# A change to a kernel

A Trainium2 kernel in raw Bass. Each change is traced through the code before it is run; then its result is given, and at the end why.

## The inputs

From the reference program:

~~~python
kernel_name = 'mk_decoder_postln_d1_seqx_r4_9ecaa2'
~~~

The reference program's inputs, by name, type and shape:

~~~text
x: float32 [4, 1024, 256]
ctx_1024: float32 [4, 77, 256]
mask_BxS2_if0: int32 [4, 77]
L0_attn_wq: float32 [1024, 256]
L0_attn_bq: float32 [1024]
L0_attn_wk: float32 [1024, 256]
L0_attn_bk: float32 [1024]
L0_attn_wv: float32 [1024, 256]
L0_attn_bv: float32 [1024]
L0_attn_wo: float32 [256, 1024]
L0_attn_bo: float32 [256]
L0_xattn_Wk: float32 [256, 256]
L0_xattn_bk: float32 [256]
L0_xattn_Wv: float32 [256, 256]
L0_xattn_bv: float32 [256]
L0_xattn_Wq: float32 [256, 256]
L0_xattn_bq: float32 [256]
L0_xattn_Woff: float32 [80, 256]
L0_xattn_boff: float32 [80]
L0_xattn_Wo: float32 [256, 256]
L0_xattn_bo: float32 [256]
L0_ffn_clip_x: float32 [1]
L0_ffn_clip_down: float32 [1]
L0_ffn_w_gate: float32 [704, 256]
L0_ffn_w_up: float32 [704, 256]
L0_ffn_w_down: float32 [256, 704]
~~~

## The kernel

This version passes the check below. Parts that the changes do not touch are left out, as marked.

~~~python
import concourse.bass as bass
from dataclasses import dataclass
import numpy as np
from concourse import mybir
from contextlib import ExitStack
F32 = mybir.dt.float32
F32R = mybir.dt.float32r
BF16 = mybir.dt.bfloat16
ALU = mybir.AluOpType
ACT = mybir.ActivationFunctionType
AX = mybir.AxisListType
B, S, E = 4, 1024, 256
H, D = 16, 64
P = 128
HALF = D // 2
GH = P // HALF
NG = H // GH
GROUPS = B * NG
KT = E // P
TT = S // P
BANK = 512
GC = GH * D
CT = GC // P
PAIRS = 2 * GROUPS
# ... lines 25 to 41 stand in the diff
X_PIECES = 2 * KT
RAW = 3
PBUF = 4
# ... lines 45 to 49 left out
def chunk_parts(c):
    parts, col = [], 0
    for qt, hf in CHUNKS[c]:
        width = min(BANK, (qt + 1) * P - hf * BANK)
# ... lines 54 to 56 left out
def causal_corners(c):
    return [(col + width) // P - 1 for qt, hf, col, width in chunk_parts(c) if (qt + 1) * P <= (hf + 1) * BANK]
# ... lines 59 to 71 stand in the diff
                    order.append(("out", i - 1, u))
                if kind != "out" and i + 1 < GROUPS:
# ... lines 74 to 79 stand in the diff
    return order + [("out", GROUPS - 1, u) for u in range(OUT_UNITS)]
# ... lines 81 to 90 stand in the diff
def attention(nc, dram, y, psum):
    ctx = ExitStack()
    with ctx:
        def sb(name, shape, dt=F32):
            return ctx.enter_context(nc.sbuf_tensor(name, shape, dt))
        def sem(name):
            return ctx.enter_context(nc.semaphore(name))
        wqk_hi, wqk_lo = (sb(f"wqk_{part}", [P, KT, 4 * P], F32R) for part in ("high", "low"))
        wv_hi, wv_lo = (sb(f"wv_{part}", [P, KT, GC], F32R) for part in ("high", "low"))
        xT_hi, xT_lo = (sb(f"xT_{part}", [P, KT, S], F32R) for part in ("high", "low"))
# ... lines 101 to 107 stand in the diff
        later = sb("later", [P, P], BF16)
# ... lines 109 to 115 stand in the diff
        chunks = [sb(f"chunks{n}", [P, 2, BANK], BF16) for n in range(MBUF)]
        maxes = sb("maxes", [P, 2, TT + TT // 2])
        maxa, maxb = maxes[:, :, 0:TT], maxes[:, :, TT:]
        negz = sb("negmax", [P, 2, TT, D], BF16)
        bias = [sb(f"bias{n}", [P, S], BF16) for n in range(2)]
# ... lines 121 to 123 left out
        osum = [sb(f"osum{n}", [P, S]) for n in range(2)]
        dcol = sb("dcol", [P, 2, TT])
        rcol = sb("rcol", [P, 2, TT])
        rows_dram = nc.dram_tensor("inverse_rows", (2, 2, S), F32).ap()
        rden = sb("rden", [P, S])
# ... lines 129 to 134 stand in the diff
        a_power = sb("a_power", [P, TT])
        ring = [psum[:, 2 * n:2 * n + 2, :] for n in range(SLOTS)]
# ... lines 137 to 140 left out
        s_top = sem("first_operands_loaded")
        s_y = sem("y_loaded")
# ... lines 143 to 149 stand in the diff
        s_ops = [sem("operands_loaded_even"), sem("operands_loaded_odd")]
# ... lines 151 to 156 stand in the diff
        s_vals = sem("values_ready")
        s_m = sem("max_scores")
# ... lines 159 to 168 left out
        s_pv = sem("pv_done")
# ... lines 170 to 187 left out
        order = slot_order()
        place = {use: k for k, use in enumerate(order)}
        pieces = {use: k for k, use in enumerate(split_order())}
        def slot(kind, n, u):
            return ring[place[kind, n, u] % SLOTS]
        def wait_slot(pe, kind, n, u):
            k = place[kind, n, u] - SLOTS
            if k < 0:
                return
            kind, n, u = order[k]
            if kind == "s":
                pe.wait_ge(s_exp, NU * n + u + 1)
            elif kind == "max":
                pe.wait_ge(s_mcopy, NCH * n + u + 1)
# ... lines 202 to 208 stand in the diff
                pe.wait_ge(s_res, OUT_UNITS * n + u + 1)
            else:
                pe.wait_ge(s_drow, n + 1)
# ... lines 212 to 216 left out
        def _(sp):
            def load_piece(kind, n, piece):
                k = pieces[kind, n, piece] - X_PIECES
                if k >= RAW:
                    sp.wait_ge(s_split, X_PIECES + k - RAW + 1)
                dst = raw[k % RAW][:, :]
                if kind == "qk":
                    src = dram["wqk"][n % NG][:, piece, :]
                elif kind == "v":
                    src, dst = dram["wv"][n % NG], dst.rearrange("p (k c) -> p k c", k=KT)
# ... lines 227 to 236 stand in the diff
                        dst = ops[p][D * hh + HALF * eo:D * hh + HALF * (eo + 1), :, tokens].bitcast(F32)
                        src = turned[D * p + HALF * hh:D * p + HALF * (hh + 1), eo, :, tokens]
                        sp.dma_start(dst, src).then_inc(loaded, 16)
            def spread_inverses(n):
# ... lines 241 to 245 left out
                for hh, rows in enumerate(HEADS):
                    sp.dma_start(rden[rows, :], rows_dram[n % 2, hh].partition_broadcast(D)).then_inc(s_rden, 16)
            sp.dma_start(wqk, dram["wqk"][0]).then_inc(s_wqk, 16)
            sp.dma_start(bqk[:, :, :], dram["bqk"].rearrange("g p c -> p g c")).then_inc(s_bqk, 16)
            for hf, tokens in enumerate(HALVES):
# ... lines 251 to 257 stand in the diff
            sp.wait_ge(s_rot, TURNS * 2)
            stack(0, HALVES[0], s_top)
            sp.wait_ge(s_rot, TURNS * QK_UNITS)
            stack(0, HALVES[1], s_ops[0])
            for kt in range(KT):
                load_piece("qk", 1, kt)
            sp.dma_start(y[:, :, :], dram["x"].rearrange("b (t p) e -> p (b t) e", p=P)).then_inc(s_y, 16)
            for i in range(GROUPS):
                n = 2 * i
# ... lines 267 to 282 stand in the diff
                    stack(0, ALL, s_ops[0])
                if i:
                    sp.wait_ge(s_out, OUT_UNITS * i)
# ... lines 286 to 292 stand in the diff
        def _(pe):
            def project_qk(i, u):
                if u == 0:
# ... lines 296 to 302 stand in the diff
                tok = slice(hf * BANK, (hf + 1) * BANK)
                if i == 0:
                    pe.wait_ge(s_first[hf], 16)
                for eo in range(2):
                    c = (2 * qk + eo) * P
# ... lines 308 to 318 left out
                last.then_inc(s_qk_done, 1)
            def project_v(i, u):
                if u == 0:
                    if i == 0:
                        pe.wait_ge(s_wv, 16)
                    else:
                        pe.wait_ge(s_split, pieces["v", i, 0] + 1)
                wait_slot(pe, "v", i, u)
                dst = slot("v", i, u)
                for t in range(TT // 2):
                    tok = slice((u * TT // 2 + t) * P, (u * TT // 2 + t + 1) * P)
# ... lines 330 to 339 left out
                last.then_inc(s_v_done, 1)
            def project_out(i, u):
# ... lines 342 to 346 left out
                for t in range(TT // 2):
                    tok = (u * TT // 2 + t) * P
# ... lines 349 to 353 left out
            def max_chunk(n, c):
                p = n % 2
                if n == 0 and c == 0:
                    pe.wait_ge(s_top, 16 * STACK_DMAS)
                if c == (2 if n == 0 else 0):
                    pe.wait_ge(s_ops[p], 16 * STACK_DMAS * (n // 2 + 1))
                wait_slot(pe, "max", n, c)
                dst = slot("max", n, c)
                for qt, hf, col, width in chunk_parts(c):
                    for hh, rows in enumerate(HEADS):
                        last = nc.tensor.matmul(dst[:, hh, col:col + width], ops[p][rows, 0, qt * P:(qt + 1) * P],
                                                ops[p][rows, 1, hf * BANK:hf * BANK + width], start=True, stop=True)
                last.then_inc(s_m, 1)
            def max_row(n):
                pe.wait_ge(s_neg, n + 1)
                wait_slot(pe, "row", n, 0)
                dst = slot("row", n, 0)
                for qt in range(TT):
                    hf, c = divmod(qt * P, BANK)
                    for hh, rows in enumerate(HEADS):
# ... lines 374 to 379 stand in the diff
                kt, hf, a, width = span(u)
                for hh, rows in enumerate(HEADS):
# ... lines 382 to 390 left out
            def weigh(n, u):
                i, p = divmod(n, 2)
                kt, hf, a, width = span(u)
                pe.wait_ge(s_exp, NU * n + u + 1)
# ... lines 395 to 398 left out
                if p == 0 and u == 0:
                    pe.wait_ge(s_vals, V_UNITS * (i + 1))
# ... lines 401 to 404 left out
                last.then_inc(s_pv, 1)
            def sums(n):
                pe.wait_ge(s_acc, NU * (n + 1))
# ... lines 408 to 414 left out
            for u in range(QK_UNITS):
                project_qk(0, u)
            for u in range(V_UNITS):
                project_v(0, u)
            pe.wait_ge(s_const, 16 * 3)
# ... lines 420 to 425 stand in the diff
                for m in range(STEPS):
                    scores(n, 2 * m)
# ... lines 428 to 433 left out
                        weigh(n, 2 * m - 2)
                        weigh(n, 2 * m - 1)
# ... lines 436 to 442 stand in the diff
                        kind, u = FULL_AT[p][m]
                        if kind == "out" and i:
                            project_out(i - 1, u)
                        if kind == "qk" and i + 1 < GROUPS:
                            project_qk(i + 1, u)
                        if kind == "v" and i + 1 < GROUPS:
# ... lines 449 to 454 stand in the diff
            weigh(PAIRS - 1, NU - 1)
            sums(PAIRS - 1)
            for u in range(OUT_UNITS):
                project_out(GROUPS - 1, u)
        @block.scalar
        def _(act):
            nc.scalar.preload_act_table(ACT.Exp)
            def copy_row(n):
                act.wait_ge(s_row, n + 1)
                nc.scalar.activation(bias[n % 2][:, :], slot("row", n, 0).rearrange("p h n -> p (h n)"), ACT.Copy)\
                  .then_inc(s_bias, 1)
            def copy_chunk(n, c):
                k = NCH * n + c
                act.wait_ge(s_m, k + 1)
# ... lines 469 to 474 stand in the diff
                if k >= PBUF:
                    act.wait_ge(s_pv, k + 1 - PBUF)
                    act.wait_ge(s_acc, k + 1 - PBUF)
                kt, hf, a, width = span(u)
                nc.scalar.activation(probs[u % PBUF][:, :, 0:width], slot("s", n, u)[:, :, 0:width], ACT.Exp,
                                     scale=1.0 / D ** 0.5).then_inc(s_exp, 1)
            def copy_out(n, hf):
                act.wait_ge(s_pv, NU * n + (4 if hf == 0 else NU))
                if n >= 2:
                    act.wait_ge(s_norm, n - 1)
                nc.scalar.activation(osum[n % 2][:, hf * BANK:(hf + 1) * BANK], obank[:, hf, :], ACT.Copy).then_inc(s_oc, 1)
            def spread_sums(n):
                act.wait_ge(s_den, n + 1)
                act.wait_ge(s_norm, n)
                nc.scalar.activation(drow[:, :], slot("den", n, 0).rearrange("p h n -> p (h n)"), ACT.Copy)\
                  .then_inc(s_drow, 1)
                act.wait_ge(s_drow, n + 1)
                act.wait_ge(s_rcol, n)
# ... lines 493 to 512 stand in the diff
                        copy_row(n + 1)
            copy_out(PAIRS - 1, 1)
            spread_sums(PAIRS - 1)
        @block.vector
        def _(dve):
            V = nc.vector
            def rotate(i, u):
# ... lines 520 to 530 stand in the diff
                    for p in range(2):
# ... lines 532 to 543 stand in the diff
                V.tensor_copy(hi, src).then_inc(s_high, 1)
                dve.wait_ge(s_high, k + 1)
                V.tensor_tensor(lo, src, hi.bitcast(F32), ALU.subtract).then_inc(s_split, 1)
            def loaded(k):
                r = k - X_PIECES
                dve.wait_ge(s_raw[r % RAW], 16 * (r // RAW + 1))
                return raw[r % RAW][:, :]
            def split_x(b, piece):
# ... lines 552 to 558 stand in the diff
                dve.wait_ge(s_qk_done, QK_UNITS * i)
                split(loaded(k), wqk_hi[:, kt, :], wqk_lo[:, kt, :], k)
            def split_v(i):
                k = pieces["v", i, 0]
# ... lines 563 to 578 stand in the diff
                src = chunks[k % MBUF]
                parts = chunk_parts(c)
                corners = causal_corners(c)
                if corners:
                    blocks = src[:, :, :].rearrange("p h (k q) -> p h k q", q=P)
                    step = corners[1] - corners[0] if len(corners) == 2 else 1
                    block = blocks[:, :, corners[0]:corners[-1] + 1:step, :]
                    mask = later[:, :].unsqueeze(1).unsqueeze(1).broadcast_to([P, 2, len(corners), P])
                    V.tensor_tensor(block, block, mask, ALU.add).then_inc(s_mmask, 1)
                    dve.wait_ge(s_mmask, len(MASKED) * n + MASKED.index(c) + 1)
                if parts[0][3] == parts[-1][3]:
                    place_of = [qt + TT // 2 * hf for qt, hf, col, width in parts]
                    step = place_of[-1] - place_of[0] if len(parts) == 2 else 1
                    width = parts[0][3]
                    V.reduce_max(maxes[:, :, place_of[0]:place_of[-1] + 1:step],
                                 src[:, :, 0:len(parts) * width].rearrange("p h (k q) -> p h k q", q=width),
                                 AX.X).then_inc(s_mread, PARTS)
                else:
                    for qt, hf, col, width in parts:
                        V.reduce_max(maxes[:, :, qt + TT // 2 * hf], src[:, :, col:col + width], AX.X)\
                         .then_inc(s_mread, PARTS // len(parts))
            def negate(n):
                dve.wait_ge(s_mread, PARTS * NCH * (n + 1))
# ... lines 602 to 604 left out
                V.tensor_scalar(negz[:, :, :, 0], maxa[:, :, :], -1.0, None, ALU.mult).then_inc(s_neg, 1)
# ... lines 606 to 609 left out
            def normalise(n):
# ... lines 611 to 615 left out
                V.tensor_tensor(ctxT[:, p, :], osum[p][:, :], rden[:, :], ALU.mult).then_inc(s_norm, 1)
            def residual(i, u):
                b = i // NG
# ... lines 619 to 624 stand in the diff
                dve.wait_ge(s_out, OUT_UNITS * i + u + 1)
                if i:
                    dve.wait_ge(s_res, OUT_UNITS * (i - 1) + u + 1)
                V.tensor_tensor(dst, dst, slot("out", i, u).rearrange("p h (t e) -> p (h t) e", e=E), ALU.add)\
                 .then_inc(s_res, 1)
            def row_statistics(b, half):
                dve.wait_ge(s_res, OUT_UNITS * NG * (b + 1))
# ... lines 632 to 638 left out
            def normalise_rows(b, half):
                dve.wait_ge(s_astd, b + 1)
                for t in range(4 * half, 4 * half + 4):
                    ins = V.tensor_scalar(y[:, b * TT + t, :], y[:, b * TT + t, :], a_mv[:, t, 0:1], a_rstd[:, t:t + 1],
                                          ALU.subtract, ALU.mult)
# ... lines 644 to 657 stand in the diff
                for m in range(STEPS):
                    if n + 1 < PAIRS:
                        for c in CHUNKS_AT[m]:
                            maximum(n + 1, c)
                    if m == LAST_CHUNKS and n + 1 < PAIRS:
                        negate(n + 1)
# ... lines 664 to 692 stand in the diff
                    if m == 4 and n:
                        normalise(n - 1)
            invert(PAIRS - 1)
            normalise(PAIRS - 1)
# ... lines 697 to 699 left out
        def _(pool):
            G = nc.gpsimd
            def mask_probs(n, u):
                pool.wait_ge(s_exp, NU * n + u + 1)
# ... lines 704 to 706 left out
            def add_probs(n, u):
# ... lines 708 to 713 left out
                if u == 0 and n == 0:
                    pool.wait_ge(s_split, X_PIECES)
# ... lines 716 to 718 left out
                src = probs[u % PBUF][:, :, 0:width]
                if kt == 0:
                    G.tensor_copy(dst, src).then_inc(s_acc, 1)
                else:
                    pool.wait_ge(s_acc, k)
                    G.tensor_tensor(dst, dst, src, ALU.add).then_inc(s_acc, 1)
            def deviations(b):
# ... lines 726 to 728 left out
                G.tensor_scalar(a_rstd[:, :], a_mv[:, :, 1], EPS, None, ALU.add).then_inc(s_adev, 1)
                pool.wait_ge(s_adev, b + 1)
                G.tensor_tensor(a_rstd[:, :], a_rstd[:, :], a_power[:, :], ALU.pow).then_inc(s_astd, 1)
            def turn(i, u):
                m = QK_UNITS * i + u
# ... lines 734 to 741 stand in the diff
            G.memset(first[:, :], 0.0).then_inc(s_set, 1)
            pool.wait_ge(s_set, 4)
            G.memset(first[0:1, :], 1.0).then_inc(s_set, 1)
            pool.wait_ge(s_set, 5)
            G.memset(first[D:D + 1, :], 1.0).then_inc(s_set, 1)
            pool.wait_ge(s_set, 6)
            for u in range(QK_UNITS):
                turn(0, u)
# ... lines 750 to 764 stand in the diff
NK = 5
# ... lines 766 to 769 left out
PIECES = 3
# ... lines 771 to 777 left out
Q = P // 4
# ... lines 779 to 782 left out
FIRST_UNITS = [("x1T", 0), ("x1T", 1), ("fold", 0), ("off", 0), ("kv", 0), ("q", 0), ("q", 1), ("i0", 0)]
# ... lines 784 to 790 left out
        kind, i = EARLIER_AT[h, u]
        return kind, b - 1, i
    if b + 1 < XB and (h, u) in LATER_AT:
        kind, i = LATER_AT[h, u]
        return kind, b + 1, i
    return None
def sample_order():
    order = [(kind, 0, i) for kind, i in FIRST_UNITS]
# ... lines 799 to 820 left out
    def sb(name, shape, dt=F32):
        return ctx.enter_context(nc.sbuf_tensor(name, shape, dt))
# ... lines 823 to 828 left out
        self.eng, self.sem, self.base, self.n = eng, sem, base, 0
# ... lines 830 to 839 left out
def cross_attention(nc, dram, y, psum, hidden):
    ctx = ExitStack()
    with ctx:
        def sb(name, shape, dt=F32):
            return ctx.enter_context(nc.sbuf_tensor(name, shape, dt))
        def sem(name):
            return ctx.enter_context(nc.semaphore(name))
# ... lines 847 to 849 left out
        wo = sb("xwo", [P, KT, E])
# ... lines 851 to 865 left out
        ctxT = sb("xctxT", [P, 2, KT, P])
# ... lines 867 to 877 left out
        pieces = [[piece_sets[m][:, n, :, :, :] for n in range(PIECES)] for m in range(2)]
# ... lines 879 to 962 left out
        order = sample_order()
# ... lines 964 to 967 left out
        def slot(kind, b, i):
            return sam[place[kind, b, i] % 2]
# ... lines 970 to 972 left out
        def _(sp):
            sp.dma_start(ident[:], dram["identf"]).then_inc(s_ident, 16)
            for dst, src in ((wqn, "xwqn"), (woff, "xwoff"), (bq_col, "bq_col")):
                sp.dma_start(dst[:], dram[src]).then_inc(s_fin, 16)
# ... lines 977 to 1004 left out
        def _(pe):
            def wait_slot(kind, b, i):
                k = place[kind, b, i] - 2
                if k < 0:
                    return
                kind, b, i = order[k]
                if kind == "s":
                    pe.wait_ge(s_vc, UNITS * b + i + 1)
                elif kind == "x1T":
                    pe.wait_ge(s_x1Tc, KT * b + i + 1)
                elif kind == "kv":
                    pe.wait_ge(s_kvr, b + 1)
                elif kind == "fold":
                    pe.wait_ge(s_foldc, 1)
                    pe.wait_ge(s_foldb, 1)
                elif kind == "off":
                    pe.wait_ge(s_offr, b + 1)
                elif kind == "q":
                    pe.wait_ge(s_qc, 2 * b + i + 1)
                elif kind == "i0":
                    pe.wait_ge(s_i0T, b + 1)
                elif kind == "cT":
                    pe.wait_ge(s_c2T, KT * b + i + 1)
                else:
                    pe.wait_ge(s_done, 2 * b + i + 1)
            def broadcast(n, k):
# ... lines 1031 to 1037 left out
                for hf in range(2):
                    row = Q * (2 * hf + hp % 2)
# ... lines 1040 to 1042 left out
            def sample(n, u):
# ... lines 1044 to 1050 left out
                for t in range(2):
                    tok = (2 * u + t) * P
# ... lines 1053 to 1101 left out
            def project_q(b, hf):
# ... lines 1103 to 1105 left out
                for t in range(TT // 2):
                    tok = (hf * TT // 2 + t) * P
# ... lines 1108 to 1131 left out
            def project_out(b, hf):
# ... lines 1133 to 1135 left out
                for t in range(TT // 2):
                    tok = (hf * TT // 2 + t) * P
# ... lines 1138 to 1179 left out
            T = nc.tensor
# ... lines 1181 to 1286 left out
        def _(dve):
# ... lines 1288 to 1330 left out
            def scale_kv(b):
                dve.wait_ge(s_kv, b + 1)
                dve.wait_ge(s_pieces, b)
                src = slot("kv", b, 0)
# ... lines 1335 to 1351 left out
            def read_off(b):
                dve.wait_ge(s_off, b + 1)
                src = slot("off", b, 0)
# ... lines 1355 to 1535 left out
        def _(pool):
            G = nc.gpsimd
# ... lines 1538 to 1555 left out
            def split_kv(b):
# ... lines 1557 to 1564 left out
                for p in range(PIECES):
                    piece = pieces[b % 2][p][:, :, :, :].rearrange("p h c d -> p (h c d)")
# ... lines 1567 to 1607 left out
TOK = BANK
# ... lines 1609 to 1612 left out
HALF_TOK = TOK // 2
# ... lines 1614 to 1623 left out
def feed_forward(nc, dram, out, y, psum, hidden):
    ctx = ExitStack()
    with ctx:
        def sb(name, shape, dt=F32):
            return ctx.enter_context(nc.sbuf_tensor(name, shape, dt))
        def sem(name):
            return ctx.enter_context(nc.semaphore(name))
# ... lines 1631 to 1725 left out
        def _(pe):
            T = nc.tensor
# ... lines 1728 to 1761 left out
            def project_down(m):
# ... lines 1763 to 1767 left out
                for t in range(2):
                    dst = psum[:, m % DOWN_BANKS, t * E:(t + 1) * E]
                    tok = slice(t * P, (t + 1) * P)
# ... lines 1771 to 1788 left out
        def _(act):
# ... lines 1790 to 1808 left out
            def h_scaled(m):
# ... lines 1810 to 1812 left out
                tok = slice(c * TOK + off * HALF_TOK, c * TOK + (off + 1) * HALF_TOK)
# ... lines 1814 to 1818 left out
            def normalised(m):
# ... lines 1820 to 1822 left out
                for t in range(2):
                    ins = A.activation(res[m % 2][:, t, :], z[m % ZBUF][:, t, :], ACT.Identity,
                                       bias=shift[m % 2][:, t:t + 1], scale=rstd[m % 2][:, t:t + 1])
# ... lines 1826 to 1848 left out
        def _(dve):
# ... lines 1850 to 1869 left out
            def multiply_up(j):
                it = tiles[j][1]
                dve.wait_ge(s_silu, j + 1)
                V.scalar_tensor_tensor(out=h_tile(j), in0=psum[:, 2 * (j % SLOTS_F) + 1, :], scalar=winv[1][:, it:it + 1],
                                       in1=silu[j % SILUS][:, :], op0=ALU.mult, op1=ALU.mult).then_inc(s_hv, 1)
# ... lines 1875 to 1887 left out
            def scale_down(m):
# ... lines 1889 to 1891 left out
                V.tensor_tensor(z[m % ZBUF][:, :, :], psum[:, m % DOWN_BANKS, :].rearrange("p (t e) -> p t e", e=E),
                                dtab[:, :].unsqueeze(1).broadcast_to([P, 2, E]), ALU.mult).then_inc(s_z, 1)
# ... lines 1894 to 1909 left out
            for n in range(2):
                V.tensor_scalar(winv[n][:, :], wscale[n][:, :], ascale[:, 0:1], None, ALU.mult).then_inc(s_scale, 1)
# ... lines 1912 to 1939 left out
        def _(pool):
            G = nc.gpsimd
# ... lines 1942 to 1946 left out
            def multiply_up(j):
                n = own(j) - 1
                pool.wait_ge(s_up, n + 1)
                G.tensor_tensor(h_tile(j), silu[j % SILUS][:, :], up[n % 2][:, :], ALU.mult).then_inc(s_hp, 1)
            def add_residual(m):
                zt = z[m % ZBUF][:, :, :]
                pool.wait_ge(s_z, m + 1)
                G.tensor_tensor(zt, zt, y[:, token_tiles(m), :], ALU.add).then_inc(s_za, 1)
            def deviations(m):
# ... lines 1956 to 1958 left out
                G.tensor_scalar(rstd[m % 2][:, :], mv[m % 2][:, :, 1], EPS, None, ALU.add).then_inc(s_dev, 1)
                G.tensor_scalar(shift[m % 2][:, :], mv[m % 2][:, :, 0], -1.0, None, ALU.mult).then_inc(s_neg, 1)
                pool.wait_ge(s_dev, 2 * m + 1)
                G.tensor_tensor(rstd[m % 2][:, :], rstd[m % 2][:, :], power[:, :], ALU.pow).then_inc(s_dev, 1)
                pool.wait_ge(s_dev, 2 * m + 2)
                pool.wait_ge(s_neg, m + 2)
                G.tensor_tensor(shift[m % 2][:, :], shift[m % 2][:, :], rstd[m % 2][:, :], ALU.mult).then_inc(s_var, 1)
            G.memset(power[:, :], -0.5).then_inc(s_neg, 1)
# ... lines 1967 to 1987 left out
def rope_tables():
    B, S, E, H, D, P = 4, 1024, 256, 16, 64, 128
# ... lines 1990 to 1994 left out
def lay_attention(x, wq, bq, wk, bk, wv, bv, wo):
# ... lines 1996 to 1998 left out
    o["xT"] = c(x.transpose(0, 2, 1).reshape(4, 2, 128, 1024).transpose(0, 2, 1, 3))
    def eo(w):
        return w.reshape(4, 4, 32, 2, -1).transpose(0, 3, 1, 2, 4).reshape(4, 2, 128, -1)
    q, k = eo(wq), eo(wk)
    w = np.concatenate([q, k], 1)
# ... lines 2004 to 2010 stand in the diff
    o["ident"] = np.eye(128).astype(bf)
# ... lines 2012 to 2014 left out
def lay_cross_attention(ctx, mask, attn_bo, Wk, bk, Wv, bv, Wq, bq, Woff, boff, Wo, bo):
# ... lines 2016 to 2034 left out
    for row in range(0, 128, 32):
# ... lines 2036 to 2048 left out
def kernel(**inputs):
# ... lines 2050 to 2060 left out
    dram = {n: nc.dram_tensor("in_" + n, v.shape, mybir.dt.from_np(v.dtype), kind="ExternalInput").ap()
# ... lines 2062 to 2066 left out
~~~

## The check

Each version is built for the chip and then run in the instruction-level simulator with its race detector on. The run must end, and the outputs must be finite and agree with the reference within bounds. A version can fail by a data race, a semaphore race, a deadlock, NaN or inf, wrong values, a read of memory that it has not written, or a refusal by the build. The simulator fills memory that was never written with NaN and refuses most reads of bytes that still belong to an earlier tile.

## Change 1, to the kernel above

~~~diff
--- before.py
+++ after.py
@@ -25,17 +25,18 @@
 UNITS_S = [(kt, hf) for hf in range(2) for kt in range(TT) if kt * P < (hf + 1) * BANK]
 NU = len(UNITS_S)
 DIAGONAL = [u for u, (kt, hf) in enumerate(UNITS_S) if kt * P >= hf * BANK]
-CHUNKS = [[(0, 0), (2, 0)], [(3, 0)], [(1, 0), (5, 1)], [(4, 0)], [(5, 0)], [(6, 0)], [(7, 0)], [(4, 1), (6, 1)], [(7, 1)]]
+CHUNKS = [[(0, 0), (2, 0)], [(3, 0)], [(1, 0), (5, 1)], [(4, 1), (6, 1)], [(7, 1)], [(4, 0)], [(5, 0)], [(6, 0)], [(7, 0)]]
 NCH = len(CHUNKS)
 PARTS = 2
 STEPS = NU // 2
-CHUNKS_AT = [range(0, 0), range(0, 3), range(3, 5), range(5, 7), range(7, 9), range(0, 0)]
+CHUNKS_AT = [range(0, 0), range(0, 2), range(2, 4), range(4, 6), range(6, 9), range(0, 0)]
 LAST_CHUNKS = max(m for m in range(STEPS) if len(CHUNKS_AT[m]))
 QK_UNITS = 4
 V_UNITS = 2
 OUT_UNITS = 2
-FULL_AT = [[None, ("qk", 0), ("qk", 1), ("qk", 2), ("qk", 3), None],
-           [("out", 0), ("out", 1), ("v", 0), ("v", 1), None, None]]
+FULL_AT = [[("qk", 0), ("qk", 1), None, None, ("qk", 2), ("qk", 3)],
+           [("out", 0), ("out", 1), None, None, ("v", 0), ("v", 1)]]
+CHUNKS_LAST = 1
 TERMS = 4
 TURNS = 2
 MBUF = 3
@@ -59,13 +60,14 @@
 MASKED = [c for c in range(NCH) if causal_corners(c)]
 def slot_order():
     order = [("qk", 0, u) for u in range(QK_UNITS)] + [("v", 0, u) for u in range(V_UNITS)]
-    order += [("max", 0, c) for c in range(NCH)] + [("row", 0, 0)]
+    order += [("max", 0, c) for c in range(NCH)] + [("bias", 0, 0), ("row", 0, 0)]
     for n in range(PAIRS):
         i, p = divmod(n, 2)
         for m in range(STEPS):
+            chunks = [("max", n + 1, c) for c in CHUNKS_AT[m]] if n + 1 < PAIRS else []
             order += [("s", n, 2 * m), ("s", n, 2 * m + 1)]
-            if n + 1 < PAIRS:
-                order += [("max", n + 1, c) for c in CHUNKS_AT[m]]
+            if m != CHUNKS_LAST:
+                order += chunks
             if FULL_AT[p][m]:
                 kind, u = FULL_AT[p][m]
                 if kind == "out" and i:
@@ -74,6 +76,8 @@
                     order.append((kind, i + 1, u))
             if m == 1 and n:
                 order.append(("den", n - 1, 0))
+            if m == CHUNKS_LAST:
+                order += chunks
             if m == STEPS - 1 and n + 1 < PAIRS:
                 order.append(("row", n + 1, 0))
     order.append(("den", PAIRS - 1, 0))
@@ -81,10 +85,10 @@
 def split_order():
     order = [("x", 0, piece) for piece in range(X_PIECES)] + [("qk", 1, kt) for kt in range(KT)]
     for i in range(GROUPS):
+        if i + 2 < GROUPS:
+            order += [("qk", i + 2, kt) for kt in range(KT)]
         if i + 1 < GROUPS:
             order.append(("v", i + 1, 0))
-        if i + 2 < GROUPS:
-            order += [("qk", i + 2, kt) for kt in range(KT)]
         if i % NG == 2 and i // NG + 1 < B:
             order += [("x", i // NG + 1, piece) for piece in range(X_PIECES)]
     return order
@@ -101,7 +105,7 @@
         raw = [sb(f"raw{n}", [P, BANK]) for n in range(RAW)]
         wo = sb("wo", [P, CT, E])
         bqk = sb("bqk", [P, NG, 4])
-        bv = sb("bv", [P, GC])
+        bvT = sb("bv_columns", [P, NG * CT])
         rot = sb("rot", [P, 4, S])
         cosE, sinE, cosO, sinO = (rot[:, n, :] for n in range(4))
         ident = sb("ident", [P, P], BF16)
@@ -109,7 +113,7 @@
         first = sb("first_rows", [P, P], BF16)
         ones = sb("ones", [P, D])
         turned = sb("turned", [P, 2, 2, S])
-        crossed = [sb(f"crossed{n}", [P, 2, BANK]) for n in range(2)]
+        staged = [sb(f"staged{n}", [P, 2, BANK]) for n in range(2)]
         ops = [sb(f"operands{n}", [P, 2, S], F32R) for n in range(2)]
         probs = [sb(f"probs{n}", [P, 2, BANK]) for n in range(PBUF)]
         vals = [sb(f"vals{n}", [P, TT, GH, D]) for n in range(2)]
@@ -129,6 +133,8 @@
         drow = rden
         ctxT = sb("ctxT", [P, CT, S])
         out_bias = sb("out_bias", [P, E])
+        wo_all = ctxT[:, :, :].rearrange("p a (b e) -> p (a b) e", e=E)
+        bv_rep = osum[0][:, :].rearrange("p (k c) -> p k c", c=P)
         a_stats = sb("a_stats", [P, TT, 6])
         a_mv = sb("a_mv", [P, TT, 2])
         a_rstd = sb("a_rstd", [P, TT])
@@ -143,7 +149,10 @@
         s_wqk = sem("first_wqk_loaded")
         s_wv = sem("first_wv_loaded")
         s_bqk = sem("bqk_loaded")
-        s_bv = sem("bv_loaded")
+        s_bv = sem("value_bias_loaded")
+        s_bvr = sem("value_bias_spread")
+        s_ob = sem("value_bias_projected")
+        s_obs = sem("output_bias_ready")
         s_raw = [sem(f"raw_piece_loaded{n}") for n in range(RAW)]
         s_wo = sem("wo_loaded")
         s_set = sem("constants_set")
@@ -151,6 +160,7 @@
         s_high = sem("high_parts")
         s_split = sem("pieces_split")
         s_qk_done = sem("qk_projected")
+        s_stage = sem("projections_staged")
         s_term = sem("rotary_terms")
         s_rot = sem("rotated")
         s_v_done = sem("v_projected")
@@ -202,7 +212,9 @@
             elif kind == "row":
                 pe.wait_ge(s_bias, n + 1)
             elif kind == "qk":
-                pe.wait_ge(s_term, TERMS * (QK_UNITS * n + u + 1))
+                pe.wait_ge(s_stage, QK_UNITS * n + u + 1)
+            elif kind == "bias":
+                pe.wait_ge(s_obs, 1)
             elif kind == "v":
                 pe.wait_ge(s_vals, V_UNITS * n + u + 1)
             elif kind == "out":
@@ -227,10 +239,6 @@
                 else:
                     src = dram["xT"][n][:, piece % KT, HALVES[piece // KT]]
                 sp.dma_start(dst, src).then_inc(s_raw[k % RAW], 16)
-            def load_v_bias(i):
-                if i:
-                    sp.wait_ge(s_vals, V_UNITS * i)
-                sp.dma_start(bv[:, :], dram["bv"][i % NG].partition_broadcast(P)).then_inc(s_bv, 16)
             def stack(p, tokens, loaded):
                 for hh in range(2):
                     for eo in range(2):
@@ -251,7 +259,9 @@
                 sp.dma_start(xT[:, :, tokens], dram["xT"][0][:, :, tokens]).then_inc(s_first[hf], 16)
                 sp.dma_start(rot[:, :, tokens], dram["rot"][:, :, tokens]).then_inc(s_tab[hf], 16)
             sp.dma_start(wv, dram["wv"][0]).then_inc(s_wv, 16)
-            load_v_bias(0)
+            sp.dma_start(bvT[:, :], dram["bvT"]).then_inc(s_bv, 16)
+            for g in range(NG):
+                sp.dma_start(wo_all[:, CT * g:CT * (g + 1), :], dram["wo"][g]).then_inc(s_bv, 16)
             for dst, src in ((ident, "ident"), (later, "later")):
                 sp.dma_start(dst[:], dram[src]).then_inc(s_const, 16)
             sp.dma_start(out_bias[:, :], dram["rows"][:, 0:E].partition_broadcast(P)).then_inc(s_const, 16)
@@ -267,16 +277,17 @@
                 if i:
                     sp.wait_ge(s_s, NU * n)
                 stack(1, ALL, s_ops[1])
+                if i % NG == 3 and i // NG + 1 < B:
+                    load_piece("x", i // NG + 1, X_PIECES - 1)
                 if i == 0:
                     sp.dma_start(wo[:, :, :], dram["wo"][0]).then_inc(s_wo, 16)
                 else:
                     spread_inverses(n - 1)
-                if i + 1 < GROUPS:
-                    load_v_bias(i + 1)
-                    load_piece("v", i + 1, 0)
                 if i + 2 < GROUPS:
                     for kt in range(KT):
                         load_piece("qk", i + 2, kt)
+                if i + 1 < GROUPS:
+                    load_piece("v", i + 1, 0)
                 if i + 1 < GROUPS:
                     sp.wait_ge(s_rot, TURNS * QK_UNITS * (i + 2))
                     sp.wait_ge(s_s, NU * (n + 1))
@@ -286,7 +297,7 @@
                     sp.dma_start(wo[:, :, :], dram["wo"][i % NG]).then_inc(s_wo, 16)
                 spread_inverses(n)
                 if i % NG == 2 and i // NG + 1 < B:
-                    for piece in range(X_PIECES):
+                    for piece in range(X_PIECES - 1):
                         load_piece("x", i // NG + 1, piece)
             spread_inverses(PAIRS - 1)
         @block.tensor
@@ -296,7 +307,9 @@
                     if i == 0:
                         pe.wait_ge(s_wqk, 16)
                     else:
-                        pe.wait_ge(s_split, max(pieces["qk", i, KT - 1], pieces["x", i // NG, X_PIECES - 1]) + 1)
+                        pe.wait_ge(s_split, pieces["qk", i, KT - 1] + 1)
+                if i and u % 2 == 0:
+                    pe.wait_ge(s_split, pieces["x", i // NG, KT * (u // 2 + 1) - 1] + 1)
                 wait_slot(pe, "qk", i, u)
                 dst = slot("qk", i, u)
                 hf, qk = divmod(u, 2)
@@ -374,6 +387,15 @@
                         last = nc.tensor.matmul(dst[rows, hf, c:c + P], negz[:, hh, qt, :],
                                                 ident[:, :], start=True, stop=True)
                 last.then_inc(s_row, 1)
+            def project_value_bias():
+                pe.wait_ge(s_bv, 16 * (NG + 1))
+                pe.wait_ge(s_bvr, 1)
+                wait_slot(pe, "bias", 0, 0)
+                dst = slot("bias", 0, 0)
+                for k in range(NG * CT):
+                    last = nc.tensor.matmul(dst[:, 0, 0:E], bv_rep[:, k, :], wo_all[:, k, :],
+                                            start=k == 0, stop=k == NG * CT - 1)
+                last.then_inc(s_ob, 1)
             def scores(n, u):
                 wait_slot(pe, "s", n, u)
                 dst = slot("s", n, u)
@@ -420,6 +442,7 @@
             pe.wait_ge(s_set, 6)
             for c in range(NCH):
                 max_chunk(0, c)
+            project_value_bias()
             max_row(0)
             for n in range(PAIRS):
                 i, p = divmod(n, 2)
@@ -436,7 +459,7 @@
                     elif n:
                         weigh(n - 1, NU - 2)
                         weigh(n - 1, NU - 1)
-                    if n + 1 < PAIRS:
+                    if m != CHUNKS_LAST and n + 1 < PAIRS:
                         for c in CHUNKS_AT[m]:
                             max_chunk(n + 1, c)
                     if FULL_AT[p][m]:
@@ -449,6 +472,9 @@
                             project_v(i + 1, u)
                     if m == 1 and n:
                         sums(n - 1)
+                    if m == CHUNKS_LAST and n + 1 < PAIRS:
+                        for c in CHUNKS_AT[m]:
+                            max_chunk(n + 1, c)
                     if m == STEPS - 1 and n + 1 < PAIRS:
                         max_row(n + 1)
             weigh(PAIRS - 1, NU - 2)
@@ -469,6 +495,18 @@
                 if k >= MBUF:
                     act.wait_ge(s_mread, PARTS * (k + 1 - MBUF))
                 nc.scalar.activation(chunks[k % MBUF][:, :, :], slot("max", n, c)[:, :, :], ACT.Copy).then_inc(s_mcopy, 1)
+            def stage(i, u):
+                m = QK_UNITS * i + u
+                act.wait_ge(s_qk_done, m + 1)
+                if m >= 2:
+                    act.wait_ge(s_rot, TURNS * (m - 1))
+                nc.scalar.activation(staged[m % 2][:, :, :], slot("qk", i, u)[:, :, :], ACT.Copy).then_inc(s_stage, 1)
+            def values(i, u):
+                act.wait_ge(s_v_done, V_UNITS * i + u + 1)
+                if u == 0 and i >= 2:
+                    act.wait_ge(s_pv, 2 * NU * (i - 1))
+                nc.scalar.activation(vals[i % 2][:, u * (TT // 2):(u + 1) * (TT // 2), :, :].rearrange("p t h d -> p t (h d)"),
+                                     slot("v", i, u).rearrange("p a (t c) -> p (a t) c", c=GC), ACT.Copy).then_inc(s_vals, 1)
             def exponentials(n, u):
                 act.wait_ge(s_s, NU * n + u + 1)
                 k = NU * n + u
@@ -493,20 +531,34 @@
                 for hh in range(2):
                     act.dma_start(dcol[:, hh, :], drow[D * hh:D * hh + 1, :].rearrange("o (p c) -> o p c", c=TT))\
                        .then_inc(s_dcol, 16)
+            for u in range(QK_UNITS):
+                stage(0, u)
+            for u in range(V_UNITS):
+                values(0, u)
             for c in range(NCH):
                 copy_chunk(0, c)
             copy_row(0)
             for n in range(PAIRS):
+                i, p = divmod(n, 2)
                 for m in range(STEPS):
                     exponentials(n, 2 * m)
                     exponentials(n, 2 * m + 1)
                     if m == 0 and n:
                         copy_out(n - 1, 1)
-                    if n + 1 < PAIRS:
+                    if m != CHUNKS_LAST and n + 1 < PAIRS:
                         for c in CHUNKS_AT[m]:
                             copy_chunk(n + 1, c)
+                    if FULL_AT[p][m] and i + 1 < GROUPS:
+                        kind, u = FULL_AT[p][m]
+                        if kind == "qk":
+                            stage(i + 1, u)
+                        if kind == "v":
+                            values(i + 1, u)
                     if m == 1 and n:
                         spread_sums(n - 1)
+                    if m == CHUNKS_LAST and n + 1 < PAIRS:
+                        for c in CHUNKS_AT[m]:
+                            copy_chunk(n + 1, c)
                     if m == 3:
                         copy_out(n, 0)
                     if m == STEPS - 1 and n + 1 < PAIRS:
@@ -520,11 +572,10 @@
                 m = QK_UNITS * i + u
                 hf, qk = divmod(u, 2)
                 tok = slice(hf * BANK, (hf + 1) * BANK)
-                src = slot("qk", i, u)
-                ev, od = src[:, 0, :], src[:, 1, :]
+                ev, od = staged[m % 2][:, 0, :], staged[m % 2][:, 1, :]
                 be, bo = (bqk[:, i % NG, 2 * qk + eo:2 * qk + eo + 1] for eo in range(2))
                 tu = turned[:, :, qk, tok]
-                dve.wait_ge(s_qk_done, m + 1)
+                dve.wait_ge(s_stage, m + 1)
                 if u == 0 and i == 0:
                     dve.wait_ge(s_bqk, 16)
                 if u == 0 and i:
@@ -532,12 +583,12 @@
                         dve.wait_ge(s_ops[p], 16 * STACK_DMAS * i)
                 if i == 0:
                     dve.wait_ge(s_tab[hf], 16)
-                if m >= 2:
-                    dve.wait_ge(s_rot, TURNS * (m - 1))
-                co = crossed[m % 2]
-                for dst, x, b, table in ((tu[:, 0, :], ev, be, cosE), (tu[:, 1, :], od, bo, cosO),
-                                         (co[:, 0, :], od, bo, sinE), (co[:, 1, :], ev, be, sinO)):
+                for dst, x, b, table in ((tu[:, 0, :], ev, be, cosE), (tu[:, 1, :], od, bo, cosO)):
                     V.scalar_tensor_tensor(out=dst, in0=x, scalar=b, in1=table[:, tok], op0=ALU.add, op1=ALU.mult)\
+                     .then_inc(s_term, 1)
+                dve.wait_ge(s_term, TERMS * m + 2)
+                for x, b, table in ((ev, be, sinO), (od, bo, sinE)):
+                    V.scalar_tensor_tensor(out=x, in0=x, scalar=b, in1=table[:, tok], op0=ALU.add, op1=ALU.mult)\
                      .then_inc(s_term, 1)
             highs = [0]
             def split(src, hi, lo, k):
@@ -552,7 +603,9 @@
                 hf, kt = divmod(piece, KT)
                 tok = HALVES[hf]
                 k = pieces["x", b, piece]
-                dve.wait_ge(s_v_done, V_UNITS * (NG * b if b else 1))
+                dve.wait_ge(s_v_done, V_UNITS * (NG * b - 1) + hf + 1 if b else V_UNITS)
+                if b:
+                    dve.wait_ge(s_qk_done, QK_UNITS * NG * b)
                 split(loaded(k) if b else xT[:, kt, tok], xT_hi[:, kt, tok], xT_lo[:, kt, tok], k)
             def split_qk(i, kt):
                 k = pieces["qk", i, kt]
@@ -563,16 +616,12 @@
                 dve.wait_ge(s_v_done, V_UNITS * i)
                 src = loaded(k).rearrange("p (k c) -> p k c", k=KT)
                 split(src, wv_hi[:, :, :], wv_lo[:, :, :], k)
-            def values(i, u):
-                dve.wait_ge(s_v_done, V_UNITS * i + u + 1)
-                if u == 0:
-                    dve.wait_ge(s_bv, 16 * (i + 1))
-                if u == 0 and i >= 2:
-                    dve.wait_ge(s_pv, 2 * NU * (i - 1))
-                src = slot("v", i, u)
-                V.tensor_tensor(vals[i % 2][:, u * (TT // 2):(u + 1) * (TT // 2), :, :].rearrange("p t h d -> p t (h d)"),
-                                src.rearrange("p a (t c) -> p (a t) c", c=GC),
-                                bv[:, :].unsqueeze(1).broadcast_to([P, TT // 2, GC]), ALU.add).then_inc(s_vals, 1)
+            def spread_value_bias():
+                dve.wait_ge(s_bv, 16 * (NG + 1))
+                V.tensor_copy(bv_rep, bvT[:, :].unsqueeze(2).broadcast_to([P, NG * CT, P])).then_inc(s_bvr, 1)
+            def add_value_bias():
+                dve.wait_ge(s_ob, 1)
+                V.tensor_tensor(out_bias[:, :], out_bias[:, :], slot("bias", 0, 0)[:, 0, 0:E], ALU.add).then_inc(s_obs, 1)
             def maximum(n, c):
                 k = NCH * n + c
                 dve.wait_ge(s_mcopy, k + 1)
@@ -619,6 +668,7 @@
                 dst = y[:, b * TT + u * (TT // 2):b * TT + (u + 1) * (TT // 2), :]
                 if i % NG == 0:
                     dve.wait_ge(s_y, 16)
+                    dve.wait_ge(s_obs, 1)
                     V.tensor_tensor(dst, dst, out_bias[:, :].unsqueeze(1).broadcast_to([P, TT // 2, E]), ALU.add)\
                      .then_inc(s_yb, 1)
                     dve.wait_ge(s_yb, OUT_UNITS * b + u + 1)
@@ -644,14 +694,14 @@
                 ins.then_inc(s_ax1, 1)
             for u in range(QK_UNITS):
                 rotate(0, u)
-            for u in range(V_UNITS):
-                values(0, u)
             for piece in range(X_PIECES):
                 split_x(0, piece)
             dve.wait_ge(s_const, 16 * 3)
             dve.wait_ge(s_set, 6)
+            spread_value_bias()
             for c in range(NCH):
                 maximum(0, c)
+            add_value_bias()
             negate(0)
             for n in range(PAIRS):
                 i, p = divmod(n, 2)
@@ -664,29 +714,26 @@
                     if n == 0 and m == 0:
                         for kt in range(KT):
                             split_qk(1, kt)
-                    if p == 1 and m == 0:
-                        if i + 1 < GROUPS:
-                            split_v(i + 1)
-                        if i >= NG and i % NG >= 2:
-                            normalise_rows(i // NG - 1, i % NG - 2)
+                    if p == 1 and m == 0 and i + 2 < GROUPS:
+                        for kt in range(KT):
+                            split_qk(i + 2, kt)
+                    if p == 1 and m == 0 and i >= NG and i % NG >= 2:
+                        normalise_rows(i // NG - 1, i % NG - 2)
+                    if p == 1 and m == 1 and i + 1 < GROUPS:
+                        split_v(i + 1)
                     if p == 1 and m < 2 and i >= NG and i % NG == 1:
                         row_statistics(i // NG - 1, m)
-                    if p == 1 and m == 4 and i + 2 < GROUPS:
-                        for kt in range(KT):
-                            split_qk(i + 2, kt)
                     if FULL_AT[p][m]:
                         kind, u = FULL_AT[p][m]
                         if kind == "out" and i:
                             residual(i - 1, u)
                         if kind == "qk" and i + 1 < GROUPS:
                             rotate(i + 1, u)
-                        if kind == "v" and i + 1 < GROUPS:
-                            values(i + 1, u)
                     if p == 1 and m == STEPS - 1 and i % NG == 2 and i // NG + 1 < B:
-                        for piece in range(2):
+                        for piece in range(KT):
                             split_x(i // NG + 1, piece)
                     if p == 0 and m == 0 and i % NG == 3 and i // NG + 1 < B:
-                        for piece in range(2, X_PIECES):
+                        for piece in range(KT, X_PIECES):
                             split_x(i // NG + 1, piece)
                     if m == 2 and n:
                         invert(n - 1)
@@ -734,8 +781,8 @@
                 hf, qk = divmod(u, 2)
                 tu = turned[:, :, qk, hf * BANK:(hf + 1) * BANK]
                 pool.wait_ge(s_term, TERMS * (m + 1))
-                G.tensor_tensor(tu[:, 0, :], tu[:, 0, :], crossed[m % 2][:, 0, :], ALU.subtract).then_inc(s_rot, 1)
-                G.tensor_tensor(tu[:, 1, :], tu[:, 1, :], crossed[m % 2][:, 1, :], ALU.add).then_inc(s_rot, 1)
+                G.tensor_tensor(tu[:, 0, :], tu[:, 0, :], staged[m % 2][:, 1, :], ALU.subtract).then_inc(s_rot, 1)
+                G.tensor_tensor(tu[:, 1, :], tu[:, 1, :], staged[m % 2][:, 0, :], ALU.add).then_inc(s_rot, 1)
             G.memset(a_power[:, :], -0.5).then_inc(s_set, 1)
             G.memset(ones[:, :], 1.0).then_inc(s_set, 1)
             G.memset(negz[:, :, :, :], 0.0).then_inc(s_set, 1)
@@ -750,15 +797,15 @@
             for n in range(PAIRS):
                 i, p = divmod(n, 2)
                 for m in range(STEPS):
+                    if p == 1 and m == 0 and i + 1 < GROUPS:
+                        turn(i + 1, QK_UNITS - 1)
                     for u in (2 * m, 2 * m + 1):
                         if u in DIAGONAL:
                             mask_probs(n, u)
                     for u in (2 * m, 2 * m + 1):
                         add_probs(n, u)
-                    if m and FULL_AT[p][m - 1] and i + 1 < GROUPS:
-                        kind, u = FULL_AT[p][m - 1]
-                        if kind == "qk":
-                            turn(i + 1, u)
+                    if p == 0 and m and FULL_AT[0][m - 1] and i + 1 < GROUPS:
+                        turn(i + 1, FULL_AT[0][m - 1][1])
                 if i >= NG and i % NG == 1 and p == 1:
                     deviations(i // NG - 1)
 M = 77
@@ -2004,7 +2051,7 @@
     o["wqk"] = c(w.reshape(4, 512, 2, 128).transpose(0, 3, 2, 1))
     o["bqk"] = c(np.concatenate([eo(bq[:, None]), eo(bk[:, None])], 1)[..., 0].transpose(0, 2, 1))
     o["wv"] = c(wv.reshape(4, 256, 2, 128).transpose(0, 3, 2, 1))
-    o["bv"] = c(bv.reshape(4, 256))
+    o["bvT"] = c(bv.reshape(8, 128).T)
     o["wo"] = c(wo.T.reshape(4, 2, 128, 256).transpose(0, 2, 1, 3))
     i = np.arange(128)
     bf = mybir.dt.np(mybir.dt.bfloat16)
~~~

### Trace

1. The diff, in order.
- Constants: CHUNKS is reordered, CHUNKS_AT becomes 0, 2, 2, 2, 3, 0 chunks per step, FULL_AT is replaced, and CHUNKS_LAST = 1 is new.
- `slot_order`: a ("bias", 0, 0) use is added, and at m == 1 the max uses now follow the full unit and "den".
- `split_order`: "qk" of i+2 comes before "v" of i+1.
- Buffers: bv becomes bvT, crossed becomes staged, wo_all is a view of ctxT and bv_rep a view of osum[0].
- Semaphores: s_bvr, s_ob, s_obs and s_stage are added; s_bv changes meaning.
- `wait_slot`: "qk" waits on s_stage, "bias" on s_obs.
- SP: the loads of bvT and the four wo groups are new, the raw piece loads are reordered, and the last x piece moves to the next group.
- PE: x waits go per half, `project_value_bias` is new, and chunks at m == 1 move after the full unit and `sums`.
- ACT: `stage` and `values` are new, with chunk copies at m == 1 after `spread_sums`.
- DVE: `rotate` works in place on staged, `split_x` waits per half, `values` is gone, two bias steps are new, and the split calls move.
- Pool: `turn` reads staged, and the turn of unit 3 moves to p == 1, m == 0.
- Host: "bvT" replaces "bv".

2. In-place rotation. Does the second pair overwrite staged before the first pair has read it? The first two ops raise s_term to 4m + 2, and `dve.wait_ge(s_term, TERMS * m + 2)` stands before the in-place pair. For m = 0 that is 2, for m = 5 it is 22, and all increments come from DVE. Then staged[:,0] = (ev+be)·sinO and staged[:,1] = (od+bo)·sinE. `turn` subtracts index 1 from tu0 and adds index 0 to tu1, which are the old formulas.

3. Reuse of staged. `stage` for m >= 2 waits `s_rot` at 2(m − 1). Turn m − 2 brings s_rot to exactly 2(m − 1), and turn m − 2 itself waited for all four terms. So m = 4 needs 6, given by turns 0 to 2. Unit 3's turn now runs at p == 1, m == 0, after the rotate at p == 0, m == 5. This reuse is ordered.

4. Split order. Pieces: x0 0–3, qk1 4–5, qk2 6–7, v1 8, qk3 9–10, v2 11, qk4 12–13, v3 14, x1 15–18, qk5 19–20. DVE splits qk(i+2) at p = 1, m = 0, v(i+1) at m = 1, x pieces 0–1 at m = 5 and pieces 2–3 at the next m = 0: the same order. SP loads x1 pieces 0–2 at the end of i = 2 and piece 3 in i = 3 before qk5. Piece 18 has k = 14 and waits s_split >= 16, which piece 15 supplies. No cycle there.

5. Is xT overwritten too early? For b = 1, half 0 waits s_v_done >= 2·3 + 1 = 7 and s_qk_done >= 16; half 1 waits 8. V unit u reads token half u, so those waits cover every reader of the old half.

6. Value bias. bv_rep is written by DVE after s_bv reaches 80, which is the full count of the five loads; s_bvr then releases PE. The eight matmuls accumulate into one bank, first with start and last with stop. The next writer of osum[0] is `copy_out(0, 0)`, gated by s_pv from matmuls issued later on PE; the Trainium skill says matmuls complete in program order. ctxT is next written by `normalise(0)` after `add_value_bias`, which waited s_ob. `residual` waits s_obs. Since the probabilities are divided by their sum, the value bias may be added as a constant after projection.

7. Slots. `ring` gives each use two banks. The Trainium skill's PSUM page gives 8 banks per partition. `obank[:, hf, :]` takes two more that accumulate across a whole pair, so SLOTS can be at most 3; its defining line is left out, and 3 fills the eight banks.

8. The p = 0 case of the new order, n = 2, m = 1: s2, s3, qk1, den, max0, max1. Number them 0 to 5. max1 (5) reuses the slot of use 2, qk1, and waits s_stage. ACT issues `stage` before `spread_sums` and before the chunk copies, and `stage` needs only qk_done and earlier turns. This closes, and the chunks' move after the full unit is matched on PE and ACT.

9. Does the same hold where the full unit is "out"? Take n = 3: i = 1, p = 1, m = 1. FULL_AT[1][1] is ("out", 1), so the order is s(3,2), s(3,3), out(0,1), den(2), max(4,0), max(4,1). With three slots max(4,1) reuses the slot of out(0,1), so PE in `max_chunk(4, 1)` executes `pe.wait_ge(s_res, OUT_UNITS * n + u + 1)` with n = 0, u = 1: s_res >= 2.

10. Who raises s_res to 2? `residual(0, 0)` runs on DVE at n = 3, m = 0 and gives 1. `residual(0, 1)` runs at n = 3, m = 1, inside `if FULL_AT[p][m]`. In the DVE loop that stands after the step's first lines, `for c in CHUNKS_AT[m]: maximum(n + 1, c)`, which the diff leaves at the top of the step.

11. What do those first lines wait for? CHUNKS_AT[1] is range(0, 2), so DVE issues `maximum(4, 0)` and then `maximum(4, 1)`. The latter waits `s_mcopy` >= 9·4 + 1 + 1 = 38. That increment is `copy_chunk(4, 1)` on ACT, which waits s_m >= 38, and s_m reaches 38 only with `max_chunk(4, 1)` on PE. PE stands on s_res >= 2. DVE cannot reach `residual(0, 1)` past its own wait.

12. Could a smaller SLOTS avoid it? With two slots max(4,0) reuses out(0,1), and `maximum(4, 0)` is likewise ahead of the residual, so the cycle remains. At n = 1 it does not arise, because `if kind == "out" and i` drops the out unit for i = 0. Before the change the max uses stood ahead of the out unit, so PE did not need the residual first.

13. Remaining places: the "v" units at m = 4 and 5 are now released by ACT. ACT issues `copy_chunk` before `values` at m = 4, and PE issues `max_chunk` before `project_v`, so those orders agree. The semaphore total cannot be formed from the printed lines.

14. Weighing: the rotary, split and bias edits close on their waits. The cycle PE (slot of out(0,1)) → DVE (`residual` behind `maximum(4, 1)`) → ACT (`copy_chunk(4, 1)`) → PE has no schedule that escapes it, and it is met at pair 3, step 1, before any output is complete. The forecast is a hang.

Verdict before the run: it deadlocks (chance of passing: 4 in 100).

### Result

The version deadlocked.

~~~text
DeadlockException: Deadlock detected!
simulate(): machine quiescent with 35 timeline(s) still parked — deadlock:
  core 0 I-11315: parked on SemWait { wait: SyncWait { sync_type: semaphore, id: 130, ant_name: Some("max_chunks_copied"), wait_mode: sem_ge_imm, wait_value: Some(38), wait_reg: None }, receive_overhead_ns: 7 }
  core 0 I-130: parked on SemWait { wait: SyncWait { sync_type: semaphore, id: 146, ant_name: Some("sums_inverted"), wait_mode: sem_ge_imm, wait_value: Some(3), wait_reg: None }, receive_overhead_ns: 0 }
  core 0 I-13511: parked on SemWait { wait: SyncWait { sync_type: semaphore, id: 138, ant_name: Some("probs_ready"), wait_mode: sem_ge_imm, wait_value: Some(41), wait_reg: None }, receive_overhead_ns: 35 }
  core 0 I-1435: parked on SemWait { wait: SyncWait { sync_type: semaphore, id: 151, ant_name: Some("residual_added"), wait_mode: sem_ge_imm, wait_value: Some(2), wait_reg: None }, receive_overhead_ns: 29 }
[cut]
~~~

## Trying a fix

Steps 9 to 11 found it. `max_chunks_copied` 38 is the wait of `maximum(4, 1)`; `residual_added` 2 is that of `max_chunk(4, 1)`. The message is cut. DVE must follow the order of PE and ACT at `CHUNKS_LAST`: full unit first, chunks after it.

~~~diff
--- before.py
+++ after.py
@@ -707,5 +707,5 @@
                 i, p = divmod(n, 2)
                 for m in range(STEPS):
-                    if n + 1 < PAIRS:
+                    if m != CHUNKS_LAST and n + 1 < PAIRS:
                         for c in CHUNKS_AT[m]:
                             maximum(n + 1, c)
@@ -730,4 +730,7 @@
                         if kind == "qk" and i + 1 < GROUPS:
                             rotate(i + 1, u)
+                    if m == CHUNKS_LAST and n + 1 < PAIRS:
+                        for c in CHUNKS_AT[m]:
+                            maximum(n + 1, c)
                     if p == 1 and m == STEPS - 1 and i % NG == 2 and i // NG + 1 < B:
                         for piece in range(KT):
~~~

`residual(0, 1)` now needs only `project_out(0, 1)`, which PE issues before both chunks, so `s_res` reaches 2 and `max_chunk(4, 1)` runs. `copy_chunk(n + 1, 3)` needs only maximum 0, issued by then at step 1. Chunk order and all counts stay. Piece loads, their splits and the x halves of later batches were traced without a cycle, but pair 3 onward has not run, so a hidden race there is the main risk. Chance of passing: 85 in 100.

The patched version passed the check.

The pass confirms the new DVE order for the whole kernel in the simulator; the patched version was not run on a chip. It cures the fault and keeps the change. It gives up maxima ahead of `rotate` at p = 0, which the cycle did not require. "needs only `project_out(0, 1)`" is false: `split_v(2)`, `s_y`, `s_obs` and `s_yb` come first too. "needs only maximum 0" leaves out `s_m`. "pair 3 onward has not run" should begin at step 1.

## Why change 1 failed

The rule comes from the code: an engine that frees a slot must not first wait for work that needs the later use of that same slot. Before the change, max uses preceded the full unit in both `slot_order` and the DVE loop, so PE filled the chunks without needing the residual.

A chip would hang too (not run): the code's semaphore waits close the cycle, and the Trainium skill's hang page counts unsatisfiable waits as a cause.

The trace in hindsight. The forecast was right, and by the real cause. Steps 9 to 11 decided it, and they hold.

Step 7 rested on the left-out value of SLOTS and on `obank` lying outside the ring. Step 12 covered two slots as well, and the wait for 2 confirms the reuse. The patched version settles that the rotary, split and value-bias edits of steps 2 to 6 stand in the simulator.

To carry over. When a change moves uses in a shared slot ring, compare each engine's issue order and the waits ahead of each release with the new slot order, including an engine loop whose lines the diff leaves in place.
